# A change to a kernel

A Trainium2 kernel in raw Bass. Each change is traced through the code before it is run; then its result is given, and at the end why.

## The inputs

The reference program's inputs, by name, type and shape:

~~~text
L0_attn_hidden_states: float32 [2, 1024, 1024]
L0_attn_Wqkv: float32 [3072, 1024]
L0_attn_q_ln_w: float32 [1024]
L0_attn_q_ln_b: float32 [1024]
L0_attn_k_ln_w: float32 [1024]
L0_attn_k_ln_b: float32 [1024]
L0_attn_Wout: float32 [1024, 1024]
L0_ffn_weight_real: float32 [1024, 1024]
L0_ffn_bias: float32 [1024]
~~~

## The kernel

This version passes the check below. Parts that the changes do not touch are left out, as marked.

~~~python
from contextlib import ExitStack
import concourse.bass as bass
from concourse import mybir
F32, F16, BF16, U16 = mybir.dt.float32, mybir.dt.float16, mybir.dt.bfloat16, mybir.dt.uint16
ALU = mybir.AluOpType
ACT = mybir.ActivationFunctionType
AX = mybir.AxisListType.X
P = 128
BATCH, SEQ, DM = 2, 1024, 1024
HEADS, DH = 32, 32
TOK = BATCH * SEQ
NT = TOK // P
KT = DM // P
QT = SEQ // P
HALF = 512
# ... lines 16 to 19 left out
VW = 2 * DH + 1
# ... lines 21 to 25 left out
def stored(j):
    return 16 * j + 16
def tile_loop(eng, step):
    step(0, 0, 0, first=True)
    with eng.Fori(0, NT // 2 - 1) as it:
# ... lines 31 to 33 left out
def staggered_loop(eng, step):
    for t in range(2):
        step(t, t, 0, t)
    with eng.Fori(1, NT // 2 - 1) as it:
# ... lines 38 to 41 left out
def build_program(nc, x, wqkv_t, wout_t, wffn_t, ffn_bias, q_w, q_b, k_w, k_b,
                  ident_h, ident_b, mask_nat, mask_tr, q_extra, k_extra, out):
    q_scr = nc.dram_tensor("q_scr", [HEADS, 2 * DH, TOK], F16, kind="Internal").ap()
    k_scr = nc.dram_tensor("k_scr", [HEADS, 2 * DH, TOK], F16, kind="Internal").ap()
    raw_scr = nc.dram_tensor("raw_scr", [NT, P, HEADS, VW], F32, kind="Internal").ap()
    v_scr = nc.dram_tensor("v_scr", [NT, P, HEADS * VW], F16, kind="Internal").ap()
    base_scr = nc.dram_tensor("base_scr", [NT, P, DM], F32, kind="Internal").ap()
    ctx = ExitStack()
    with ctx:
        WORDS = 52864
        arena = ctx.enter_context(nc.sbuf_tensor("arena", [P, WORDS], F32))
        small = ctx.enter_context(nc.sbuf_tensor("small", [P, 288], F32))
        def f32(at, n):
            return arena[:, at:at + n]
        def f16(at, n):
            return arena[:, at:at + n // 2].bitcast(F16)
        at = 0
        idh = f16(at, P); at += P // 2
        idb = arena[:, at:at + P // 2].bitcast(BF16); at += P // 2
        mnat = arena[:, at:at + P // 2].bitcast(BF16); at += P // 2
        mtr = arena[:, at:at + P // 2].bitcast(BF16); at += P // 2
# ... lines 63 to 74 stand in the diff
        xh = [f16(split_at + s * DM, DM) for s in range(2)]
        xl = [f16(split_at + s * DM + DM // 2, DM) for s in range(2)]
        qhl = [f16(split_at + s * DM, 2 * DM).rearrange("p (h s d) -> p h s d", h=HEADS, s=2)
# ... lines 78 to 83 stand in the diff
        alpha = f32(vst_at, DM)
        vst = [f16(vst_at + s * HEADS * VW // 2, HEADS * VW).rearrange("p (h c) -> p h c", h=HEADS)
               for s in range(2)]; at += HEADS * VW
        ln_at = at
        ln_w = {"q": f32(at, DM), "k": f32(at + DM, DM)}; at += 2 * DM
        ln_b = {"q": f32(at, DM), "k": f32(at + DM, DM)}; at += 2 * DM
        assert at <= WORDS, at
        XNT_AT, W0_AT, W1_AT = START, START + KT * TOK, START + KT * TOK + KT * DM
        VTILE = HEADS * VW // 2
# ... lines 93 to 103 stand in the diff
        ph = [v.bitcast(BF16)[:, 1:2 * PCOLS:2] for v in p32]
        pl = [f16(v + PCOLS, PCOLS) for v in p_at]
# ... lines 106 to 129 stand in the diff
        var_eps = [small[:, 28 + s:29 + s] for s in range(2)]
        rs = [small[:, 30 + s:31 + s] for s in range(2)]
        nb = [small[:, 32 + s:33 + s] for s in range(2)]
        expo, eps_x, eps_qk, plus_sx, minus_sx = (small[:, c:c + 1] for c in range(44, 49))
        plain = [small[:, 49 + s:50 + s] for s in range(2)]
        minus = [small[:, 51 + s:52 + s] for s in range(2)]
        negm = [small[:, 56 + 8 * s:64 + 8 * s].bitcast(F16) for s in range(2)]
        rrow = [small[:, 72 + P // 2 * s:72 + P // 2 * (s + 1)].bitcast(F16) for s in range(2)]
        recc = [small[:, 200 + HEADS * s:200 + HEADS * (s + 1)] for s in range(2)]
        ps = ctx.enter_context(nc.psum_tensor("ps", [P, 8, HALF], F32))
        def banks(b, n):
            return ps[:, b:b + n, :].rearrange("p b n -> p (b n)")
        def bank16(b):
            return ps[:, b, :].bitcast(F16)
        def sem(name):
            return ctx.enter_context(nc.semaphore(name))
        const_ld = sem("const_ld")
        bc_ld = sem("bc_ld")
        bias_ld = sem("bias_ld")
        wf_ld = [sem(f"wf_ld{j}") for j in range(KT)]
        x_ld = [sem(f"x_ld{s}") for s in range(2)]
# ... lines 151 to 153 left out
        v_st = [sem(f"v_st{s}") for s in range(2)]
        v_ld = [sem(f"v_ld{b}") for b in range(BATCH)]
# ... lines 156 to 159 left out
        raw_ld = [sem(f"raw_ld{s}") for s in range(2)]
        base_ld = [sem(f"base_ld{s}") for s in range(2)]
        out_st = [sem(f"out_st{s}") for s in range(2)]
        setup = sem("setup")
        ones_set = sem("ones_set")
        alpha_set = sem("alpha_set")
        nb_part = sem("nb_part")
        w_hi = sem("w_hi")
# ... lines 168 to 174 stand in the diff
        ve_done = sem("ve_done")
        pow_done = sem("pow_done")
        rstd_done = sem("rstd_done")
        xn_done = sem("xn_done")
        xh_done = sem("xh_done")
        xl_done = sem("xl_done")
        xt_done = sem("xt_done")
        xth_out = sem("xth_out")
        xtl_out = sem("xtl_out")
        mm_done = sem("mm_done")
# ... lines 185 to 199 left out
        plp_done = sem("plp_done")
        plv_done = sem("plv_done")
# ... lines 202 to 215 left out
        w_src = [None, wqkv_t[:, 0:DM], wqkv_t[:, DM:2 * DM], wqkv_t[:, 2 * DM:3 * DM], wout_t]
        F, Q, K, V, WO = range(5)
        LNQ = {Q: "q", K: "k"}
        STEPS = 2 * HEADS
        NAT = [[(0, 0, P, 0), (1, 0, 2 * P, P)], [(2, 0, 3 * P, 0)], [(3, 0, 4 * P, 0)]]
        for i in range(4, QT):
            NAT += [[(i, 0, HALF, 0)], [(i, HALF, P * (i + 1) - HALF, 0)]]
        NB = len(NAT) + 1
        SC = []
        for t in range(QT):
            SC += [(t, max(q0, P * t), q0 + HALF - max(q0, P * t))
                   for q0 in range(P * t // HALF * HALF, SEQ, HALF)]
        NS = len(SC)
        LAST_SC = [max(c for c, x in enumerate(SC) if x[0] == t) for t in range(QT)]
        RB = 3
# ... lines 231 to 236 stand in the diff
            return c if n[1] == 0 else c - 1 + (c >= ROW_AT)
        def row_item(n):
            return NB - 1 if n[1] == STEPS - 1 else NB + ROW_AT - 1
        def step_no(n, per_step=1, more=0):
            return n[0] * (4 * per_step) + (n[1] * per_step + more)
        block = ctx.enter_context(nc.Block())
        @block.sync
        def _(sp):
            def load_x(t, p, j):
                sp.wait_ge(xn_done, slot_free(t))
                sp.dma_start(xc[p], x[bass.ds(t * P, P), :]).then_inc(x_ld[p], 16)
            def load_w(blk, t, p, j):
                sp.wait_ge(w_hi, slot_free(t + NT * (blk - 1)))
                sp.wait_ge(w_lo, slot_free(t + NT * (blk - 1)))
                sp.dma_start(stage[p], w_src[blk][bass.ds(j * P, P), p * HALF:(p + 1) * HALF])\
                  .then_inc(w_ld[p], 16)
            def store_base(t, p):
                sp.wait_ge(mm_out, ready(t))
                sp.dma_start(base_scr[bass.ds(t, 1), :, :].rearrange("o p n -> p (o n)"), fb[p])\
                  .then_inc(base_st[p], 16)
            for t in range(2):
                load_x(t, t, 0)
            for dst, src in ((idh, ident_h), (idb.bitcast(U16), ident_b), (mnat.bitcast(U16), mask_nat),
                             (mtr.bitcast(U16), mask_tr)):
# ... lines 261 to 283 stand in the diff
                        load_w(blk, j * 2 + p, p, j)
            def store_v(t, p):
                sp.wait_ge(vl_done, ready(t))
                sp.dma_start(v_scr[bass.ds(t, 1), :, :].rearrange("o p n -> p (o n)"),
                             vst[p].rearrange("p h c -> p (h c)")).then_inc(v_st[p], 16)
            def load_head(n):
                s, b, h = n[1] % STACKS, n[1] % 2, n[0] * 2 + n[1] // 2
                toks = slice(b * SEQ, (b + 1) * SEQ)
                sp.wait_ge(st_done, step_no(n, NS, NS))
                hq = q_scr[bass.ds(h, 1), :, toks].rearrange("o r t -> (o r) t")
                hk = k_scr[bass.ds(h, 1), :, toks].rearrange("o r t -> (o r) t")
                ex = k_extra[bass.ds(h, 1), :, :].rearrange("o r t -> (o r) t")
# ... lines 296 to 301 left out
            def load_row(n):
                sp.wait_ge(nat_out, step_no(n, NB, ready(row_item(n), RB)))
                sp.dma_start(qs[n[1] % STACKS][0:1, :], rrow[n[1] % 2][0:QT, :])\
                  .then_inc(r_ld[n[1] % 2], 16)
            def store_raw(n, half):
                b, h = n[1] % 2, n[0] * 2 + n[1] // 2
                tile = b * QT + 4 * half
                sp.wait_ge(raw_out, step_no(n, 2, ready(half)))
                sp.dma_start(raw_scr[tile:tile + 4, :, bass.ds(h, 1), :]
                             .rearrange("i p o c -> p i (o c)"),
                             raw[half].rearrange("p (i c) -> p i c", c=VW)).then_inc(raw_st[half], 16)
            def load_v(t, n):
                sp.dma_start(f16(v_at[t], n * HEADS * VW).rearrange("p (t c) -> p t c", t=n),
                             v_scr[t:t + n].rearrange("t p c -> p t c")).then_inc(v_ld[t // QT], 16)
            for t in range(2):
                load_w(WO, t, t, 0)
            for s in range(2):
                sp.wait_ge(t_st[s], stored(NT))
            for s in range(STACKS):
                sp.dma_start(ks[s][0:DH], q_extra).then_inc(extra_ld, 16)
                sp.dma_start(qs[s][0:DH], q_extra).then_inc(extra_ld, 16)
            sp.wait_ge(extra_ld, 16 * 2 * STACKS)
# ... lines 324 to 338 stand in the diff
            for s in range(2):
                sp.wait_ge(v_st[s], stored(NT // 2))
            load_v(QT, 4)
            load_v(QT + 4, 3)
            load_v(NT - 1, 1)
            def four_steps(i):
                for r in range(4):
# ... lines 346 to 349 left out
            with sp.Fori(0, STEPS // 4 - 1) as i:
                four_steps(i)
            for n in range(STEPS - 4, STEPS - 1):
                if n < STEPS - 2:
# ... lines 354 to 356 left out
            def load_tile(t, p):
                sp.wait_ge(osum_done, slot_free(t))
                sp.wait_ge(recc_done, slot_free(t))
                sp.dma_start(rawc[p].rearrange("p h c -> p (h c)"),
                             raw_scr[bass.ds(t, 1), :, :, :].rearrange("o p h c -> p (o h c)"))\
                  .then_inc(raw_ld[p], 16)
            def load_base(t, p):
                sp.wait_ge(c_out, slot_free(t))
                sp.dma_start(basec[p], base_scr[bass.ds(t, 1), :, :].rearrange("o p n -> p (o n)"))\
                  .then_inc(base_ld[p], 16)
                sp.dma_start(xres[p], x[bass.ds(t * P, P), :]).then_inc(base_ld[p], 16)
            def store_out(t, p):
                sp.wait_ge(c_out, ready(t))
                sp.dma_start(out[bass.ds(t * P, P), :], outc[p]).then_inc(out_st[p], 16)
            sp.wait_ge(pv_done, 2 * (STEPS - 1) + 4)
            for half in range(2):
                sp.wait_ge(raw_st[half], stored(STEPS - 1))
            for t in range(2):
                load_tile(t, t)
            sp.dma_start(bias, ffn_bias.partition_broadcast(P)).then_inc(bias_ld, 16)
            for half in range(2):
                store_raw((0, STEPS - 1), half)
            for t in range(2):
                load_base(t, t)
            for half in range(2):
                sp.wait_ge(raw_st[half], stored(STEPS))
            def c_step(t, p, last=False):
                if not last:
# ... lines 385 to 388 left out
            with sp.Fori(1, NT // 2 - 1) as j:
# ... lines 390 to 392 left out
            c_step(NT - 1, 1, last=True)
            for p in range(2):
                store_out(NT - 2 + p, p)
            for p in range(2):
                sp.wait_ge(out_st[p], stored(NT // 2))
        @block.gpsimd
        def _(pool):
# ... lines 400 to 405 left out
            def variance_plus(g, p, eps):
                pool.wait_ge(stats, ready(g))
                nc.gpsimd.tensor_tensor(var_eps[p], mv[p][:, 1:2], eps, ALU.add).then_inc(ve_done, 1)
                pool.wait_ge(ve_done, g + 1)
            def f_step(t, p):
                variance_plus(t, p, eps_x)
                nc.gpsimd.tensor_tensor(plain[p], var_eps[p], expo, ALU.pow).then_inc(pow_done, 1)
                pool.wait_ge(pow_done, t + 1)
                pool.wait_ge(xn_done, slot_free(t))
                nc.gpsimd.tensor_tensor(minus[p], plain[p], minus_sx, ALU.mult)
                nc.gpsimd.tensor_tensor(rs[p], plain[p], plus_sx, ALU.mult).then_inc(nb_part, 1)
                pool.wait_ge(nb_part, t + 1)
# ... lines 418 to 429 stand in the diff
            for blk in (Q, K):
                def qk_step(t, p, j, first=False):
                    g, q = t + NT * blk, t + NT * (blk - 1)
                    variance_plus(g, p, eps_qk)
                    pool.wait_ge(u_done, slot_free(q))
                    nc.gpsimd.tensor_tensor(rs[p], var_eps[p], expo, ALU.pow).then_inc(rstd_done, 1)
                    pool.wait_ge(hi_done, ready(q))
                    nc.gpsimd.tensor_tensor(qhl[p][:, :, 1, :],
                                            u[p].rearrange("p (h d) -> p h d", h=HEADS),
                                            qhl[p][:, :, 0, :], ALU.subtract).then_inc(lo_done, 1)
                tile_loop(pool, qk_step)
            for s in range(2):
                pool.wait_ge(base_st[s], stored(NT // 2))
            for s in range(2):
# ... lines 444 to 458 stand in the diff
                nc.gpsimd.tensor_tensor(basec[p], basec[p], bias, ALU.add).then_inc(resid_done, 1)
            def c_step(t, p, j, first=False):
                pool.wait_ge(osum_done, ready(t))
                pool.wait_ge(recc_done, ready(t))
                o = oc[p].rearrange("p (h d) -> p h d", h=HEADS)
                nc.gpsimd.tensor_tensor(o, o, recc[p].rearrange("p (h o) -> p h o", o=1)
# ... lines 465 to 471 stand in the diff
        def _(act):
            for s in (w_hi, xn_done, xh_done, xth_out, hi_done, qt_out, vh_done, raw_out,
                      oh_done, oth_out):
                act.sem_inc(s, RING)
            act.sem_inc(exp_done, RB)
            for s in (*t_st, *v_st, *raw_st):
                act.sem_inc(s, 16)
            def split_hi(blk, t, p, j):
                act.wait_ge(w_ld[p], j * 16 + (16 * KT * (blk - 1) + 16))
                nc.scalar.activation(wsl[blk % 2][:, bass.ds(j, 1), 0, p * HALF:(p + 1) * HALF]
                                     .rearrange("p o n -> p (o n)"), stage[p], ACT.Copy, scale=SW)\
# ... lines 483 to 489 stand in the diff
                act.wait_ge(x_ld[p], j * 16 + 16)
                act.wait_ge(rstd_done, ready(t))
                act.wait_ge(xl_done, slot_free(t))
                nc.scalar.activation(u[p], xc[p], ACT.Identity, bias=nb[p], scale=rs[p])\
                  .then_inc(xn_done, 1)
                act.wait_ge(xn_done, ready(t))
                act.wait_ge(xt_done, slot_free(t))
# ... lines 497 to 507 stand in the diff
                for p in range(2):
                    xt_high(j * 2 + p - 1, 1 - p)
                    split_hi(Q, j * 2 + p, p, j)
                    normalize_x(j * 2 + p, p, j)
            xt_high(NT - 1, 1)
            def turn_out(scr, q, t, p, stores):
                act.wait_ge(qt_done, ready(q))
                act.wait_ge(t_st[p], stored(stores))
                half = HEADS // 4
                for c in range(2):
                    ins = nc.scalar.activation(
                        tbuf[p][:, c * half:(c + 1) * half, :],
                        bank16(4 + 2 * p + c).rearrange("p (j t) -> p j t", t=P), ACT.Copy)
                ins.then_inc(qt_out, 1)
                act.wait_ge(qt_out, ready(q))
                dst = scr.rearrange("h r t -> (h r) t").rearrange("(j p) t -> p j t", p=P)
                act.dma_start(dst[:, :, bass.ds(t * P, P)], tbuf[p]).then_inc(t_st[p], 16)
            for s in range(2):
                act.wait_ge(base_st[s], stored(NT // 2))
            for blk in (Q, K):
                act.wait_ge(mm_done, NT * blk)
                def qk_step(t, p, j, first=False):
                    q = t + NT * (blk - 1)
                    split_hi(blk + 1, t, p, j)
                    if not first:
                        before = (j if p else j - 1) + NT // 2 * (blk - 1)
                        turn_out({Q: q_scr, K: k_scr}[blk], q - 1, t - 1, 1 - p, before)
# ... lines 535 to 542 left out
            act.wait_ge(mm_done, NT * V)
            act.wait_ge(ones_v, 2)
            def v_step(t, p, j, first=False):
                split_hi(WO, t, p, j)
                if first:
                    turn_out(k_scr, 2 * NT - 1, NT - 1, 1, NT - 1)
                act.wait_ge(mm_out, ready(t + NT * V))
                act.wait_ge(v_st[p], stored(j))
# ... lines 551 to 553 left out
            def exps(n, c):
                p = n[1] % 2
                t, q0, w = SC[c]
                act.wait_ge(st_done, step_no(n, NS, c + 1 + STACKS * NS))
                if c == 0:
                    act.wait_ge(pv_done, step_no(n, 2, 2))
                at = OFF[t] + q0 - P * t
                nc.scalar.activation(p32[p][:, at:at + w], ps[:, SCB[c % RB], q0 % HALF:q0 % HALF + w],
                                     ACT.Exp, scale=SCALE).then_inc(exp_done, 1)
            def raw_copy(n, half):
                act.wait_ge(pv_done, step_no(n, 2, half + 5))
                act.wait_ge(raw_st[half], step_no(n, 16, 16))
                nc.scalar.activation(raw[half], ps[:, PVB[half], 0:4 * VW], ACT.Copy)\
                  .then_inc(raw_out, 1)
            def b_step(n, first=False):
                for c in range(NS):
                    exps(n, c)
                    if c in (6, 11) and not first:
                        raw_copy((n[0], n[1] - 1), c // 11)
            act.wait_ge(mm_done, NT * 4)
            b_step((0, 0), first=True)
            b_step((0, 1))
            with act.Fori(0, STEPS // 4 - 1) as i:
                for r in range(4):
                    b_step((i, 2 + r))
            b_step((0, STEPS - 2))
            b_step((0, STEPS - 1))
            for half in range(2):
                raw_copy((0, STEPS - 1), half)
            def ot_high(t, p):
                act.wait_ge(ott_done, ready(t))
                act.wait_ge(c_done, slot_free(t))
                nc.scalar.activation(ot[p][:, :, 0, :],
                                     bank16(4 + 2 * p).rearrange("p (k t) -> p k t", k=KT),
# ... lines 588 to 597 left out
        def _(dve):
# ... lines 599 to 604 left out
            nc.vector.memset(ones, 1.0).then_inc(ones_set, 1)
            def split_lo(blk, t, p, j):
                dve.wait_ge(w_hi, ready(t + NT * (blk - 1)))
                part = [wsl[blk % 2][:, bass.ds(j, 1), s, p * HALF:(p + 1) * HALF]
# ... lines 609 to 611 left out
            def statistics(g, p, between):
                for c in range(2):
                    ins = nc.vector.bn_stats(bst[p][:, 6 * c:6 * c + 6], xc[p][:, c * HALF:(c + 1) * HALF])
                ins.then_inc(bn_part, 1)
                dve.wait_ge(bn_part, g + 1)
                dve.wait_ge(rstd_done, slot_free(g))
                between()
                nc.vector.bn_aggr(mv[p], bst[p]).then_inc(stats, 1)
            def f_out(t, p, j):
                dve.wait_ge(mm_done, t + 1)
                dve.wait_ge(base_st[p], stored(j))
# ... lines 623 to 629 stand in the diff
                dve.wait_ge(xh_done, ready(t))
                nc.vector.tensor_tensor(xl[p], u[p], xh[p], ALU.subtract).then_inc(xl_done, 1)
            def f_step(t, p, j, last=False):
                xt_low(t - 1, 1 - p)
                if last:
                    split_lo(Q, t, p, j)
                else:
                    dve.wait_ge(x_ld[1 - p], (j + p) * 16 + 16)
                    statistics(t + 1, 1 - p, lambda: split_lo(Q, t, p, j))
                x_low(t, p)
                f_out(t - 2, p, j - 1)
            for t in range(2):
                dve.wait_ge(x_ld[t], 16)
                statistics(t, t, lambda: None)
            for t in range(2):
                x_low(t, t)
            xt_low(0, 0)
            for j in range(KT):
# ... lines 648 to 655 stand in the diff
            nc.vector.tensor_scalar(alpha, banks(2, 2), 1.0 / (DM * SX), None, ALU.mult)\
              .then_inc(alpha_set, 1)
            dve.wait_ge(alpha_set, 1)
            with dve.Fori(1, NT // 2 - 1) as j:
                for p in range(2):
                    f_step(j * 2 + p, p, j)
            f_step(NT - 2, 0, NT // 2 - 1)
            f_step(NT - 1, 1, NT // 2 - 1, last=True)
# ... lines 664 to 666 left out
            def clipped(g, p):
                dve.wait_ge(mm_done, g + 1)
# ... lines 669 to 673 left out
            for blk in (Q, K):
                def qk_step(t, p, j, first=False):
# ... lines 676 to 679 left out
                    statistics(g, p, lambda: split_lo(blk + 1, t, p, j))
# ... lines 681 to 685 left out
                    nc.vector.scalar_tensor_tensor(u[p], u[p], rs[p], b, ALU.mult, ALU.add)\
                      .then_inc(u_done, 1)
                tile_loop(dve, qk_step)
            def maxima(n, c):
                p = n[1] % 2
                dve.wait_ge(nat_done, step_no(n, NB, nat_item(n, c) + 1))
                for i, key, width, col in NAT[c]:
                    at = i if key == 0 else i + 4
                    ins = nc.vector.tensor_reduce(negm[p][:, at:at + 1],
                                                  ps[:, NATB[nat_item(n, c) % RB], col:col + width],
                                                  AX, ALU.max, negate=True)
                ins.then_inc(nat_out, 1)
                if c == len(NAT) - 1:
                    dve.wait_ge(nat_out, step_no(n, NB, ready(nat_item(n, c), RB)))
                    nc.vector.tensor_tensor(negm[p][:, 4:8], negm[p][:, 4:8], negm[p][:, 8:12],
                                            ALU.min).then_inc(negm_done, 1)
            def row_out(n):
                p = n[1] % 2
                dve.wait_ge(nat_done, step_no(n, NB, row_item(n) + 1))
                dve.wait_ge(r_ld[p], n[0] * 32 + stored(n[1] // 2))
                nc.vector.tensor_copy(rrow[p][0:QT, :], bank16(NATB[row_item(n) % RB])[0:QT, 0:P])\
                  .then_inc(nat_out, 1)
            def v_step(t, p, j, edge):
# ... lines 709 to 717 left out
                clipped(t + NT * V, p)
                split_lo(WO, t, p, j)
# ... lines 720 to 723 left out
                  .then_inc(vl_done, 1)
            staggered_loop(dve, v_step)
            def low_part(n, t):
                p = n[1] % 2
                dve.wait_ge(exp_done, step_no(n, NS, ready(LAST_SC[t], RB)))
                cols = slice(OFF[t], OFF[t] + SEQ - P * t)
                nc.vector.tensor_tensor(pl[p][:, cols], p32[p][:, cols], ph[p][:, cols], ALU.subtract)\
                  .then_inc(plv_done, 1)
# ... lines 732 to 745 stand in the diff
                for r in range(4):
# ... lines 747 to 754 stand in the diff
                nc.vector.reciprocal(recc[p], rawc[p][:, :, 2 * DH:VW].rearrange("p h c -> p (h c)"))\
                  .then_inc(recc_done, 1)
                dve.wait_ge(ol_done, slot_free(t))
                nc.vector.tensor_tensor(oc[p].rearrange("p (h d) -> p h d", h=HEADS),
                                        rawc[p][:, :, 0:DH], rawc[p][:, :, DH:2 * DH], ALU.add)\
                  .then_inc(osum_done, 1)
            def c_out_step(t, p, j):
                dve.wait_ge(c_done, ready(t))
                dve.wait_ge(resid_done, ready(t))
                dve.wait_ge(out_st[p], stored(j))
                nc.vector.scalar_tensor_tensor(outc[p], banks(2 * p, 2), 1.0 / (SX * SW), basec[p],
                                               ALU.mult, ALU.add).then_inc(c_out, 1)
            def ot_low(t, p):
                dve.wait_ge(ott_done, ready(t))
                dve.wait_ge(c_done, slot_free(t))
                nc.vector.tensor_copy(ot[p][:, :, 1, :],
                                      bank16(5 + 2 * p).rearrange("p (k t) -> p k t", k=KT))\
# ... lines 772 to 787 left out
        def _(pe):
# ... lines 789 to 793 left out
            def turn_x(t, p):
# ... lines 795 to 797 left out
                for c, part in enumerate((xh[p], xl[p])):
                    for k in range(KT):
                        ins = nc.tensor.transpose(bank16(4 + 2 * p + c)[:, k * P:(k + 1) * P],
                                                  part[:, k * P:(k + 1) * P], idh)
                ins.then_inc(xt_done, 1)
            def product(dst, lhs, wparts, passes, between=None):
                order = [(a, b) for a in range(2) for b in range(2) if (a, b) in passes]
                for k in range(KT):
                    for a, b in order:
                        for c in range(2):
                            ins = nc.tensor.matmul(dst[c], lhs(k, a),
                                                   wparts[:, k, b, c * HALF:(c + 1) * HALF],
                                                   start=(k == 0 and (a, b) == order[0]),
                                                   stop=(k == KT - 1 and (a, b) == order[-1]))
                    if between and k < KT - 1:
                        between(k)
                return ins
            THREE = ((0, 0), (0, 1), (1, 0))
            TWO = ((0, 0), (1, 0))
# ... lines 817 to 823 stand in the diff
                pe.wait_ge(xtl_out, ready(t))
                block_product(F, t, p)
            for t in range(2):
                turn_x(t, t)
# ... lines 828 to 837 stand in the diff
            f_product(1, 1)
            with pe.Fori(1, NT // 2 - 1) as j:
                for p in range(2):
                    turn_x(j * 2 + p + 1, 1 - p)
                    f_product(j * 2 + p, p)
            turn_x(NT - 1, 1)
            f_product(NT - 2, 0)
            f_product(NT - 1, 1)
            def turn_qk(q, p):
                pe.wait_ge(lo_done, ready(q))
                pe.wait_ge(qt_out, slot_free(q))
                for m in range(HEADS // 2):
                    src = qhl[p][:, 2 * m:2 * m + 2, :, :].rearrange("p h s d -> p (h s d)")
                    ins = nc.tensor.transpose(bank16(4 + 2 * p + m // 8)[:, (m % 8) * P:(m % 8 + 1) * P],
                                              src, idh)
                ins.then_inc(qt_done, 1)
            for blk in (Q, K):
                pe.wait_ge(w_lo, ready(NT * blk - 1))
                def step(t, p, j, first=False):
                    block_product(blk, t, p)
                    if blk == K or not first:
                        turn_qk(t + (NT * (blk - 1) - 1), 1 - p)
                tile_loop(pe, step)
            def nat(n, c):
                s = n[1] % STACKS
                pe.wait_ge(nat_out, step_no(n, NB, slot_free(nat_item(n, c))))
                for i, key, width, col in NAT[c]:
                    dst = ps[:, NATB[nat_item(n, c) % RB], col:col + width]
                    diagonal = key + width == P * (i + 1)
                    ins = nc.tensor.matmul(dst, qs[s][:, i * P:(i + 1) * P], ks[s][:, key:key + width],
                                           start=True, stop=not diagonal)
                    if diagonal:
                        ins = nc.tensor.matmul(dst[:, width - P:width], idb, mnat, start=False, stop=True)
                ins.then_inc(nat_done, 1)
            def row(n):
                pe.wait_ge(negm_done, step_no(n) + 1)
                pe.wait_ge(nat_out, step_no(n, NB, slot_free(row_item(n))))
                nc.tensor.transpose(bank16(NATB[row_item(n) % RB])[0:QT, 0:P], negm[n[1] % 2][:, 0:QT], idh)\
# ... lines 876 to 878 left out
            pe.wait_ge(w_lo, ready(NT * V - 1))
            NAT_BESIDE = [[c for c in range(len(NAT)) if c * (KT - 1) // len(NAT) == k]
                          for k in range(KT)]
            def v_step(t, p, j, edge):
                if edge not in (NT - 2, NT - 1):
                    block_product(V, t, p)
# ... lines 885 to 897 left out
                block_product(V, t, p, between)
            staggered_loop(pe, v_step)
            def scores(n, c):
                s = n[1] % STACKS
                t, q0, w = SC[c]
                pe.wait_ge(exp_done, step_no(n, NS, slot_free(c)))
                dst = ps[:, SCB[c % RB], q0 % HALF:q0 % HALF + w]
                diagonal = q0 == P * t
                ins = nc.tensor.matmul(dst, ks[s][:, t * P:(t + 1) * P], qs[s][:, q0:q0 + w],
                                       start=True, stop=not diagonal)
                if diagonal:
                    ins = nc.tensor.matmul(dst[:, 0:P], idb, mtr, start=False, stop=True)
                ins.then_inc(st_done, 1)
# ... lines 911 to 919 stand in the diff
                for t in range(i + 1):
                    at = OFF[t] + P * (i - t)
                    rhs = vtile[b * QT + t][:, bass.ds(h, 1), :].rearrange("p o c -> p (o c)")
                    for part in (ph[p], pl[p]):
                        ins = nc.tensor.matmul(dst, part[:, at:at + P], rhs,
                                               start=(t == 0 and part is ph[p]),
                                               stop=(t == i and part is pl[p]))
                if i % 4 == 3:
                    ins.then_inc(pv_done, 1)
            PV_AFTER = {1: 0, 2: 1, 3: 2, 4: 3, 6: 4, 8: 5, 9: 6, 10: 7}
            def b_step(n, first=False, last=False, final=False):
                nxt, prv = (n[0], n[1] + 2), (n[0], n[1] - 1)
                pe.wait_ge(r_ld[n[1] % 2], n[0] * 32 + stored(n[1] // 2 + 1))
                if not last:
                    head_loaded(nxt)
                for c in range(NS):
                    scores(n, c)
                    if c == ROW_AT and not final:
                        row((n[0], n[1] + 1))
                    if c < len(NAT) and not last:
                        nat(nxt, c)
                    if c in PV_AFTER and not first:
# ... lines 942 to 948 stand in the diff
                for r in range(4):
                    b_step((i, 2 + r))
            b_step((0, STEPS - 2), last=True)
            b_step((0, STEPS - 1), last=True, final=True)
            for i in range(QT):
                with_v((0, STEPS - 1), i)
            def turn_o(t, p):
# ... lines 956 to 958 left out
                for c, part in enumerate((oh[p], ol[p])):
                    for k in range(KT):
                        ins = nc.tensor.transpose(bank16(4 + 2 * p + c)[:, k * P:(k + 1) * P],
                                                  part[:, k * P:(k + 1) * P], idh)
                ins.then_inc(ott_done, 1)
            def out_product(t, p):
# ... lines 965 to 967 left out
                product([ps[:, 2 * p + c, :] for c in range(2)], lambda k, a: ot[p][:, k, a, :],
                        wo, THREE).then_inc(c_done, 1)
            def c_step(t, p, j, edge):
                turn_o(t, p)
                if edge == 1:
                    pe.wait_ge(raw_out, ready(2 * STEPS - 1))
                if edge != 0:
                    out_product(t - 1, 1 - p)
            pe.wait_ge(exp_done, ready(NS * STEPS - 1, RB))
            pe.wait_ge(nat_out, ready(NB * STEPS - 1, RB))
# ... lines 978 to 999 left out
def kernel(**inputs):
# ... lines 1001 to 1005 left out
    arrays = {
        "x": a["L0_attn_hidden_states"].reshape(TOK, DM),
# ... lines 1008 to 1018 left out
    out = nc.dram_tensor("out_dram", (TOK, DM), F32, kind="ExternalOutput").ap()
# ... lines 1020 to 1022 left out
~~~

## The check

Each version is built for the chip and then run in the instruction-level simulator with its race detector on. The run must end, and the outputs must be finite and agree with the reference within bounds. A version can fail by a data race, a semaphore race, a deadlock, NaN or inf, wrong values, a read of memory that it has not written, or a refusal by the build. The simulator fills memory that was never written with NaN and refuses most reads of bytes that still belong to an earlier tile. The race detector takes semaphore waits and drains, with what follows from them, as order. Queue order serves between TensorE's matmuls and transposes, except in the row-tile case below; on another engine it does not order a compute instruction's write after an earlier compute instruction's read, whatever the distance. It also counts as data races, when nothing orders them, two engines on one PSUM bank and 32-partition quadrant, reads included; two matmuls from different row tiles of one tiling mode into one bank and quadrant; and two Pool instructions in which different Q7 cores both read or both write the same 16 partitions, the cores being counted from each operand's start partition. A wait on an engine's compute instruction covers its earlier compute instructions. Most reads of SBUF or PSUM bytes last written under another tensor's name are refused, padding included.

## Change 1, to the kernel above

~~~diff
--- before.py
+++ after.py
@@ -63,12 +63,13 @@
         ones = f32(at, P); at += P
         START = at
         at = START
-        xnt = f16(at, KT * 2 * TOK).rearrange("p (k s t) -> p k s t", k=KT, s=2); at += KT * TOK
+        xnt = f16(at, KT * 2 * TOK).rearrange("p (t k s c) -> p t k s c", t=NT, k=KT, s=2)
+        at += KT * TOK
         wsl = [f16(at + s * KT * DM, KT * 2 * DM).rearrange("p (k s n) -> p k s n", k=KT, s=2)
                for s in range(2)]; at += 2 * KT * DM
         wf = [f32(START + KT * TOK + KT * DM + j * DM, DM) for j in range(KT)]
         stage = [f32(at + s * HALF, HALF) for s in range(2)]; at += 2 * HALF
-        asum = f32(at, DM); at += DM
+        asum = [f32(at, DM)]; at += DM
         xc = [f32(at + s * DM, DM) for s in range(2)]; at += 2 * DM
         u = [f32(at + s * DM, DM) for s in range(2)]; at += 2 * DM
         split_at = at
@@ -78,6 +79,7 @@
                for s in range(2)]; at += 2 * DM
         turn_at = at
         fb = [f32(turn_at + s * DM, DM) for s in range(2)]
+        asum += [f32(turn_at + 2 * DM, DM)]
         tbuf = [f16(turn_at + s * DM, 2 * DM).rearrange("p (j t) -> p j t", j=HEADS // 2)
                 for s in range(2)]; at += 4 * DM
         vst_at = at
@@ -93,11 +95,11 @@
         PCOLS = sum(SEQ - P * t for t in range(QT))
         OFF = [sum(SEQ - P * s for s in range(t)) for t in range(QT)]
         PWORDS = PCOLS + PCOLS // 2
-        v_at = [XNT_AT + t * VTILE for t in range(QT)]
-        p_at = [XNT_AT + QT * VTILE, W1_AT]
-        assert p_at[0] + PWORDS <= W0_AT and PWORDS <= KT * DM
+        p_at = [XNT_AT + QT * DM, W1_AT]
         low_at = W1_AT + KT * DM
+        v_at = [XNT_AT + t * VTILE for t in range(QT - 1)] + [ln_at + VTILE]
         v_at += [low_at + t * VTILE for t in range(QT - 1)] + [ln_at]
+        assert (QT - 1) * VTILE <= QT * DM and PWORDS <= QT * DM and PWORDS <= KT * DM
         assert low_at + (QT - 1) * VTILE <= turn_at
         vtile = [f16(v, HEADS * VW).rearrange("p (h c) -> p h c", h=HEADS) for v in v_at]
         p32 = [f32(v, PCOLS) for v in p_at]
@@ -106,24 +108,21 @@
         STACKS = 4
         qs = [f16(turn_at + s * SEQ // 2, SEQ) for s in range(STACKS)]
         ks = [f16(turn_at + (STACKS + s) * SEQ // 2, SEQ) for s in range(STACKS)]
-        raw = [f32(ln_at + VTILE + s * 4 * VW, 4 * VW) for s in range(2)]
-        assert VTILE + 8 * VW <= 4 * DM
+        raw = [f32(ln_at + 2 * VTILE + s * 4 * VW, 4 * VW) for s in range(2)]
+        assert 2 * VTILE + 8 * VW + DM <= 4 * DM
         at = XNT_AT
         rawc = [f32(at + s * HEADS * VW, HEADS * VW).rearrange("p (h c) -> p h c", h=HEADS)
                 for s in range(2)]; at += 2 * HEADS * VW
         oc = [f32(at + s * DM, DM) for s in range(2)]; at += 2 * DM
         oh = [f16(at + s * DM, DM) for s in range(2)]
         ol = [f16(at + s * DM + DM // 2, DM) for s in range(2)]; at += 2 * DM
-        assert at <= p_at[0]
-        at = p_at[0]
         ot = [f16(at + s * DM, 2 * DM).rearrange("p (k s t) -> p k s t", k=KT, s=2) for s in range(2)]
         at += 2 * DM
         basec = [f32(at + s * DM, DM) for s in range(2)]; at += 2 * DM
         outc = [f32(at + s * DM, DM) for s in range(2)]; at += 2 * DM
         assert at <= W0_AT
         xres = [f32(vst_at + s * DM, DM) for s in range(2)]
-        bias = f32(ln_at + VTILE + 8 * VW, DM)
-        assert VTILE + 8 * VW + DM <= 4 * DM
+        bias = f32(ln_at + 2 * VTILE + 8 * VW, DM)
         wo = wsl[0]
         bst = [small[:, 12 * s:12 * s + 12] for s in range(2)]
         mv = [small[:, 24 + 2 * s:26 + 2 * s] for s in range(2)]
@@ -168,7 +167,8 @@
         w_lo = sem("w_lo")
         sign_done = sem("sign_done")
         abs_done = sem("abs_done")
-        asum_done = sem("asum_done")
+        asump_done = sem("asump_done")
+        asumv_done = sem("asumv_done")
         alpha_sum = sem("alpha_sum")
         bn_part = sem("bn_part")
         stats = sem("stats")
@@ -231,6 +231,7 @@
         NATB, SCB, PVB = (4, 5, 6), (7, 0, 1), (2, 3)
         assert NB % RB == 0 and NS % RB == 0
         POOL_T, DVE_T = (0, 1, 2, 4), (3, 5, 6, 7)
+        POOL_END, DVE_END = (0, 3), (1, 2, 4, 5, 6, 7)
         SCALE = float(DH) ** -0.5
         ROW_AT = 5
         def nat_item(n, c):
@@ -261,23 +262,24 @@
                 sp.dma_start(dst, src).then_inc(const_ld, 16)
             for j in range(KT):
                 sp.dma_start(wf[j], wffn_t[j * P:(j + 1) * P, :]).then_inc(wf_ld[j], 16)
-            load_x(2, 0, 1)
+                if j == KT // 2 - 1:
+                    load_x(2, 0, 1)
             for t in range(2):
                 load_w(Q, t, t, 0)
             for dst, src in ((ln_w["q"], q_w), (ln_b["q"], q_b), (ln_w["k"], k_w), (ln_b["k"], k_b)):
                 sp.dma_start(dst, src.partition_broadcast(P)).then_inc(bc_ld, 16)
-            def f_step(t, p, j, last=False):
-                load_w(Q, t, p, j)
-                if not last:
-                    load_x(t + 1, 1 - p, j + p)
-                store_base(t - 2, p)
+            load_w(Q, 2, 0, 1)
+            load_x(3, 1, 1)
             with sp.Fori(1, NT // 2 - 1) as j:
-                for p in range(2):
-                    f_step(j * 2 + p, p, j)
-            f_step(NT - 2, 0, NT // 2 - 1)
-            f_step(NT - 1, 1, NT // 2 - 1, last=True)
-            for p in range(2):
-                store_base(NT - 2 + p, p)
+                load_w(Q, j * 2 + 1, 1, j)
+                load_x(j * 2 + 2, 0, j + 1)
+                store_base(j * 2 - 2, 0)
+                load_w(Q, j * 2 + 2, 0, j + 1)
+                load_x(j * 2 + 3, 1, j + 1)
+                store_base(j * 2 - 1, 1)
+            load_w(Q, NT - 1, 1, NT // 2 - 1)
+            for t in range(NT - 4, NT):
+                store_base(t, t % 2)
             for blk in (K, V):
                 with sp.Fori(0, NT // 2) as j:
                     for p in range(2):
@@ -324,15 +326,22 @@
             for r in range(STACKS):
                 load_head((0, r))
             store_v(0, 0)
-            with sp.Fori(1, NT // 2) as j:
+            with sp.Fori(1, QT // 2 + 1) as j:
+                for p in range(2):
+                    load_w(WO, j * 2 + p, p, j)
+                    store_v(j * 2 + p - 1, 1 - p)
+            sp.wait_ge(mm_done, NT * V + QT)
+            for s in range(2):
+                sp.wait_ge(v_st[s], stored(QT // 2))
+            load_v(0, 4)
+            load_v(4, 3)
+            load_v(QT - 1, 1)
+            with sp.Fori(QT // 2 + 1, NT // 2) as j:
                 for p in range(2):
                     load_w(WO, j * 2 + p, p, j)
                     store_v(j * 2 + p - 1, 1 - p)
             load_row((0, 0))
             store_v(NT - 1, 1)
-            sp.wait_ge(mm_done, NT * 4)
-            load_v(0, 4)
-            load_v(4, 4)
             load_row((0, 1))
             sp.wait_ge(w_lo, ready(NT * 4 - 1))
             sp.wait_ge(vl_done, ready(NT - 1))
@@ -418,12 +427,12 @@
                 nc.gpsimd.tensor_tensor(nb[p], mv[p][:, 0:1], minus[p], ALU.mult).then_inc(rstd_done, 1)
             for t in range(2):
                 f_step(t, t)
-            for j in range(1, KT):
+            for j in range(1, KT // 2):
                 pool.wait_ge(abs_done, j + 1)
                 if j > 1:
-                    pool.wait_ge(asum_done, j - 1)
-                nc.gpsimd.tensor_tensor(asum, wf[0] if j == 1 else asum, wf[j], ALU.add)\
-                  .then_inc(asum_done, 1)
+                    pool.wait_ge(asump_done, j - 1)
+                nc.gpsimd.tensor_tensor(asum[0], wf[0] if j == 1 else asum[0], wf[j], ALU.add)\
+                  .then_inc(asump_done, 1)
             with pool.Fori(1, NT // 2) as i:
                 for p in range(2):
                     f_step(i * 2 + p, p)
@@ -444,15 +453,18 @@
                 nc.gpsimd.memset(vst[s][:, :, 2 * DH:VW], 1.0).then_inc(ones_v, 1)
             def low_parts(n):
                 p = n[1] % 2
-                for t in POOL_T:
+                for t in POOL_END if n[1] >= STEPS - 2 else POOL_T:
                     pool.wait_ge(exp_done, step_no(n, NS, ready(LAST_SC[t], RB)))
                     cols = slice(OFF[t], OFF[t] + SEQ - P * t)
                     nc.gpsimd.tensor_tensor(pl[p][:, cols], p32[p][:, cols], ph[p][:, cols],
                                             ALU.subtract).then_inc(plp_done, 1)
-            with pool.Fori(0, STEPS // 4) as i:
+            with pool.Fori(0, STEPS // 4 - 1) as i:
                 for r in range(4):
                     low_parts((i, r))
+            for n in range(STEPS - 4, STEPS):
+                low_parts((0, n))
             def residual(t, p, j):
+                pool.wait_ge(bias_ld, 16)
                 pool.wait_ge(base_ld[p], j * 32 + 32)
                 nc.gpsimd.tensor_tensor(basec[p], basec[p], xres[p], ALU.add).then_inc(xres_done, 1)
                 pool.wait_ge(xres_done, t + 1)
@@ -465,7 +477,6 @@
                                         .broadcast_to([P, HEADS, DH]), ALU.mult).then_inc(o_done, 1)
                 if not first:
                     residual(t - 1, 1 - p, j if p else j - 1)
-            pool.wait_ge(bias_ld, 16)
             tile_loop(pool, c_step)
             residual(NT - 1, 1, NT // 2 - 1)
         @block.scalar
@@ -483,7 +494,7 @@
                   .then_inc(w_hi, 1)
             def xt_high(t, p):
                 act.wait_ge(xt_done, ready(t))
-                nc.scalar.activation(xnt[:, :, 0, bass.ds(t * P, P)],
+                nc.scalar.activation(xnt[:, bass.ds(t, 1), :, 0, :].rearrange("p o k c -> p (o k) c"),
                                      bank16(4 + 2 * p).rearrange("p (k t) -> p k t", k=KT), ACT.Copy)\
                   .then_inc(xth_out, 1)
             def normalize_x(t, p, j):
@@ -497,11 +508,12 @@
                 nc.scalar.activation(xh[p], u[p], ACT.Copy).then_inc(xh_done, 1)
             for t in range(2):
                 normalize_x(t, t, 0)
-            xt_high(0, 0)
             for j in range(KT):
                 act.wait_ge(wf_ld[j], 16)
                 nc.scalar.activation(wsl[F][:, j, 0, :], wf[j], ACT.Sign).then_inc(sign_done, 1)
-            act.wait_ge(asum_done, KT - 1)
+            xt_high(0, 0)
+            act.wait_ge(asump_done, KT // 2 - 1)
+            act.wait_ge(asumv_done, KT // 2 - 1)
             for t in range(2):
                 split_hi(Q, t, t, 0)
             with act.Fori(1, NT // 2) as j:
@@ -623,7 +635,7 @@
                 nc.vector.tensor_tensor(fb[p], banks(2 * p, 2), alpha, ALU.mult).then_inc(mm_out, 1)
             def xt_low(t, p):
                 dve.wait_ge(xt_done, ready(t))
-                nc.vector.tensor_copy(xnt[:, :, 1, bass.ds(t * P, P)],
+                nc.vector.tensor_copy(xnt[:, bass.ds(t, 1), :, 1, :].rearrange("p o k c -> p (o k) c"),
                                       bank16(5 + 2 * p).rearrange("p (k t) -> p k t", k=KT))\
                   .then_inc(xtl_out, 1)
             def x_low(t, p):
@@ -648,8 +660,15 @@
                 dve.wait_ge(sign_done, j + 1)
                 nc.vector.scalar_tensor_tensor(wf[j], wf[j], -1.0, wf[j], ALU.mult, ALU.max)\
                   .then_inc(abs_done, 1)
-            dve.wait_ge(x_ld[0], 32)
-            statistics(2, 0, lambda: None)
+                if j == KT // 2:
+                    dve.wait_ge(x_ld[0], 32)
+                    statistics(2, 0, lambda: None)
+            for j in range(KT // 2 + 1, KT):
+                dve.wait_ge(abs_done, j + 1)
+                if j > KT // 2 + 1:
+                    dve.wait_ge(asumv_done, j - KT // 2 - 1)
+                nc.vector.tensor_tensor(asum[1], wf[KT // 2] if j == KT // 2 + 1 else asum[1], wf[j],
+                                        ALU.add).then_inc(asumv_done, 1)
             for t in range(2):
                 split_lo(Q, t, t, 0)
             dve.wait_ge(alpha_sum, 1)
@@ -732,14 +751,17 @@
             LOW_BEFORE = {5: 5, 6: 6, 7: 7}
             def b_step(n, first=False, last=False, final=False):
                 for c in range(len(NAT)):
-                    if c in LOW_BEFORE and not first:
+                    if c in LOW_BEFORE and not first and not final:
                         low_part((n[0], n[1] - 1), LOW_BEFORE[c])
                     if c == ROW_AT and not final:
                         row_out((n[0], n[1] + 1))
                     if not last:
                         maxima((n[0], n[1] + 2), c)
-                    if c == 9:
+                    if c == 9 and not last:
                         low_part(n, DVE_T[0])
+                if last:
+                    for t in DVE_END:
+                        low_part(n, t)
             b_step((0, 0), first=True)
             b_step((0, 1))
             with dve.Fori(0, STEPS // 4 - 1) as i:
@@ -747,8 +769,6 @@
                     b_step((i, 2 + r))
             b_step((0, STEPS - 2), last=True)
             b_step((0, STEPS - 1), last=True, final=True)
-            for t in DVE_T[1:]:
-                low_part((0, STEPS - 1), t)
             def sums(t, p, j):
                 dve.wait_ge(raw_ld[p], j * 16 + 16)
                 dve.wait_ge(o_done, slot_free(t))
@@ -817,7 +837,7 @@
             def block_product(blk, t, p, between=None):
                 pe.wait_ge(mm_out, slot_free(t + NT * blk))
                 product([ps[:, 2 * p + c, :] for c in range(2)],
-                        lambda k, a: xnt[:, k, a, bass.ds(t * P, P)],
+                        lambda k, a: xnt[:, bass.ds(t, 1), k, a, :].rearrange("p o c -> p (o c)"),
                         wsl[blk % 2], TWO if blk == F else THREE, between).then_inc(mm_done, 1)
             def f_product(t, p):
                 pe.wait_ge(xth_out, ready(t))
@@ -828,10 +848,12 @@
             pe.wait_ge(sign_done, KT)
             f_product(0, 0)
             pe.wait_ge(ones_set, 1)
-            pe.wait_ge(asum_done, KT - 1)
+            pe.wait_ge(asump_done, KT // 2 - 1)
+            pe.wait_ge(asumv_done, KT // 2 - 1)
             for c in range(2):
-                ins = nc.tensor.matmul(ps[:, 2 + c, :], ones, asum[:, c * HALF:(c + 1) * HALF],
-                                       start=True, stop=True)
+                for s in range(2):
+                    ins = nc.tensor.matmul(ps[:, 2 + c, :], ones, asum[s][:, c * HALF:(c + 1) * HALF],
+                                           start=(s == 0), stop=(s == 1))
             ins.then_inc(alpha_sum, 1)
             turn_x(2, 0)
             pe.wait_ge(alpha_set, 1)
@@ -911,9 +933,13 @@
             def with_v(n, i):
                 p, b, h = n[1] % 2, n[1] % 2, n[0] * 2 + n[1] // 2
                 half = i // 4
-                for low_done, tiles in ((plp_done, POOL_T), (plv_done, DVE_T)):
+                end = n[1] >= STEPS - 2
+                for low_done, tiles in (((plp_done, POOL_END), (plv_done, DVE_END)) if end else
+                                        ((plp_done, POOL_T), (plv_done, DVE_T))):
                     if i in tiles:
-                        pe.wait_ge(low_done, step_no(n, 4, tiles.index(i) + 1))
+                        before = n[1] - (STEPS - 2) if end else 0
+                        pe.wait_ge(low_done, step_no((n[0], n[1] - before), 4,
+                                                     before * len(tiles) + tiles.index(i) + 1))
                 if i % 4 == 0:
                     pe.wait_ge(raw_out, step_no(n, 2, slot_free(half)))
                 dst = ps[:, PVB[half], (i % 4) * VW:(i % 4 + 1) * VW]
@@ -942,7 +968,7 @@
                         with_v(prv, PV_AFTER[c])
             pe.wait_ge(mm_out, ready(NT * 4 - 1))
             b_step((0, 0), first=True)
-            pe.wait_ge(v_ld[0], 16 * 2)
+            pe.wait_ge(v_ld[0], 16 * 3)
             b_step((0, 1))
             pe.wait_ge(v_ld[1], 16 * 3)
             with pe.Fori(0, STEPS // 4 - 1) as i:
~~~

### Trace

1. The diff, hunk by hunk.
   - `xnt` becomes tile-major `p t k s c`. `asum` becomes a list, its second half at `turn_at + 2 * DM`.
   - `p_at[0]`, `v_at`, `raw` and `bias` move. Phase C buffers are packed without the jump to `p_at[0]`.
   - `asum_done` splits into `asump_done` and `asumv_done`. `POOL_END` and `DVE_END` are new.
   - SP: `load_x(2)` goes among the `wf` loads, the F loop is rotated, and `load_v` of batch 0 moves into the V phase.
   - Pool: half the sum, new end tiles, and the `bias_ld` wait goes into `residual`.
   - ACT: `xt_high(0, 0)` comes after the signs, and there are two asum waits.
   - DVE: `statistics(2)` moves into the abs loop, the other half of the sum is added, and the low parts of the last two steps move.
   - PE: new `xnt` slice, four alpha matmuls, new `with_v` waits, and `v_ld[0]` is waited to 48.

2. Addresses in words. START = 384, W0_AT = 16768, W1_AT = 24960, low_at = 33152. Stage runs to 34176 and `asum[0]` to 35200. xc ends at 37248, u at 39296, split at 41344 = turn_at. `fb` and `tbuf` fill 41344..43392. `asum[1]` fills 43392..44416, so it is disjoint from both. vst_at = 45440, ln_at = 47520, end 51616 ≤ 52864. `qs`/`ks` cover `asum[1]` only after the `t_st` waits, long after alpha. Closed.

3. `xnt` access. One tile is 8·2·128 halves = 1024 words. The write `[:, ds(t,1), :, 0, :]` has strides o 2048 and k 256. With 8·256 = 2048, `(o k)` merges, giving [128, 8, 128] like the PSUM source. The PE slice merges a size-1 `o` with 128 contiguous `c`, and `wsl[...][:, bass.ds(j, 1), 0, ...]` already has that form. The stationary operand is 128 unit-step columns. `f_product` still waits `xth_out` and `xtl_out`. Closed.

4. Sums. Pool j = 1..3 waits `abs_done` 2, 3, 4 and `asump_done` 1, 2, so it ends at 3. DVE j = 5..7 waits `abs_done` 6, 7, 8 and, for j = 6, 7, `asumv_done` 1, 2, so it ends at 3. All of wf[0..7] is covered once. Can `split_hi(Q)` overwrite `wf` (which is `wsl[1]`) early? ACT waits both at `KT // 2 - 1` = 3, and `split_lo` follows `w_hi`. PE waits both too. Each bank 2+c gets start on s=0 and stop on s=1, one group at a time, so the zero-region rule in the Trainium skill's PSUM page is kept. `f_product(1, 1)` follows `alpha_set`.

5. Early `statistics(2, 0)` after abs 4. It needs `x_ld[0]` = 32, and `load_x(2)` waits only for `xn_done` of tile 0. ACT gives that before any sign, so SP does not wait on `wf` in a circle. Is `bst[0]` overwritten while `bn_aggr` of tile 0 still reads? The chain stats → Pool → `rstd_done` → `xn_done` → x load → `x_ld` orders it. Pool needs only `abs_done` 4 before `f_step(2)`. The moved `xt_high(0, 0)` is needed first by `f_product(0, 0)`, which also wants all the signs.

6. Rotated SP loop. Before it: load_w 2, load_x 3. j=1: w3, x4, store 0, w4, x5, store 1. j=3: w7, x8, store 4, w8, x9, store 5. j=6: w13, x14, store 10, w14, x15, store 11. Then w15 and stores 12..15. Nothing is missing or doubled. Deadlock? Store k is preceded by w(k+3), which needs `split_lo(k+1)`, and by x(k+4), which needs normalize(k+2). Both need DVE only as far as `x_low(k+1)` in `f_step(k+1)`. Store k is first needed by `f_out(k+2)` inside `f_step(k+4)`. No cycle.

7. `load_v` in the V phase. The first loop j=1..4 issues WO loads 2..9 and stores 1..8, the second j=5..7 issues loads 10..15 and stores 9..14, then store 15. `mm_done` ≥ 48 + 8 means V tiles 0..7 are done. Those `xnt` tiles fill 384..8576, and v tiles 0..6 fill 384..7664. Tiles 8..15, still being read, start at 8576. Disjoint.

8. v tile 7 sits at 48560..49600, over `ln_w["k"]` and a little of `ln_b["q"]`. Does K-phase DVE still read them? SP waited earlier for `t_st[s]` at `stored(NT)`: every K transpose is stored, so every K normalisation is finished. Tile 15 is at 47520..48560, `raw` at 49600..50120, `bias` at 50120..51144. No overlap.

9. `v_st[0]` ≥ 80 while store 8 may be in flight: can its partial increments stand in for store 6? The DMA page of the Trainium skill warns of two DMAs sharing one semaphore. For tile 8, j=4, ACT runs `act.wait_ge(v_st[p], stored(j))` = 80 before writing `vst[0]`. Store 8 waits `vl_done` of tile 8. The DVE line joining `vh_done` to `vl_done` is left out; the low half needs the high half. So 80 stands before store 8 is issued. `v_st[1]` has exactly four stores (1, 3, 5, 7). Three loads give `v_ld[0]` = 48, as PE waits.

10. The removed `mm_done` wait at NT*4: batch 1 loads go to low_at and ln_at, after `w_lo` and `vl_done` of the last tile, which implies all products. ACT still waits `mm_done` 64 before writing `p32[0]` at 8576..13184.

11. Low parts at the end. Both counters stand at 248 after step 61. On DVE, step 61's tiles 5, 6, 7 are in b_step 62, since `not final` holds there. Step 62 adds Pool 2 and DVE 6 (250, 254), and step 63 the same (252, 260). PE for 62 waits 248 + index + 1. For 63, `before` = 1 gives 248 + len + index + 1. Tiles (0,3) and (1,2,4,5,6,7) cover 0..7 once. Pool loops i=0..14 for steps 0..59, then 60..63. Mid trip (7, 2) is below STEPS-2 and uses `POOL_T`.

12. Cycle at the end? DVE does `row_out` of 63 before its step-62 parts, so PE's `r_ld` wait is served. Those parts need only `exp_done` of 62, whose scores precede b_step 63. ACT's `raw_copy` of 62 comes after exps(63, 6), while PE makes half 0 after scores 4. No cycle.

13. Phase C packing. rawc 384..4544, oc to 6592, oh/ol to 8640, ot to 10688, basec to 12736, outc to 14784. `ol[1]` reaches 64 words into `p32[0]`. SP waits `pv_done` 130 before the first `load_tile`, so step 62 is finished, and with it batch 0's v tiles and every Pool and DVE read of `p32[0]`, since PE waited on all of them. Step 63 uses region 1 and batch 1 tiles. oc, oh and ot follow through `raw_ld`.

14. `bias_ld` now stands before the only use of `bias`. The first `c_step` is ordered by `osum_done`, itself after `raw_ld`.

15. No fault is met first, because none was found. The riskiest new access is the load of v tiles 0..7 over `xnt` and ln memory while V products run. `sp.wait_ge(mm_done, NT * V + QT)` closes it, with the tile-major layout and the earlier `t_st` waits. What remains uncertain is the left-out DVE V-step lines behind step 9. The forecast is a pass.

Verdict before the run: it passes the check (chance of passing: 90 in 100).

### Result

The version passed the check.

## Why change 1 passed

A near version failed with a data race:

~~~text
RaceCondition: Single-core race (core 0)
WRITE(arena) without proper synchronization with prior op READ(arena) which is PE instruction #66, but this WRITE is only synchronized with PE instructions through #32. The current op is SDMA packets on HWDGE queue of SP (qSPDynamicHW) engines 0,1,2,3,4,5,6,7,8,9,10,11,12,13,14,15 (#24 on engine 0).
Prior Instruction I-3024 :  PE Matmult out=[dt.float32@ps_set+1024:[[4096, 128], [1, 512]]] in=[dt.float32@arena_set+35200:[[52864, 128], [1, 512]], dt.float32@arena_set+256:[[52864, 128], [1, 128]]] start_tensor_calc=False stop_tensor_calc=True tile_size=(128, 128) tile_position=(0, 0) 
[cut]
~~~

From that version to this one:

~~~diff
--- before.py
+++ after.py
@@ -70,5 +70,5 @@
         wf = [f32(START + KT * TOK + KT * DM + j * DM, DM) for j in range(KT)]
         stage = [f32(at + s * HALF, HALF) for s in range(2)]; at += 2 * HALF
-        asum = [f32(at + s * DM, DM) for s in range(2)]; at += DM
+        asum = [f32(at, DM)]; at += DM
         xc = [f32(at + s * DM, DM) for s in range(2)]; at += 2 * DM
         u = [f32(at + s * DM, DM) for s in range(2)]; at += 2 * DM
@@ -80,4 +80,5 @@
         turn_at = at
         fb = [f32(turn_at + s * DM, DM) for s in range(2)]
+        asum += [f32(turn_at + 2 * DM, DM)]
         tbuf = [f16(turn_at + s * DM, 2 * DM).rearrange("p (j t) -> p j t", j=HEADS // 2)
                 for s in range(2)]; at += 4 * DM
~~~

The placement of `asum[1]` decides it. The passing code keeps `asum[0]` at words 34176..35200 and adds `asum += [f32(turn_at + 2 * DM, DM)]`, words 43392..44416: above `fb` and `tbuf` (41344..43392) and below `vst_at` = 45440. Only `ks` later covers it, and those loads follow the `t_st` waits.

The near version wrote `asum = [f32(at + s * DM, DM) for s in range(2)]; at += DM`. That is two buffers with room for one, so `asum[1]` began at 35200, which is `xc[0]`. The message shows exactly this: a PE matmul reading `arena_set+35200` with the ones at +256 (the s = 1, c = 0 alpha matmul), and an SP queue DMA writing there.

The write is likely `load_x` of tile 4. `load_x` waits only for `xn_done`. Through `xt_done` that reaches the 32 transposes of the first two `turn_x` calls, matching "through #32", and never the alpha matmul at #66.

The rule, from the check and the message, is that a write must be ordered after the earlier read of the same bytes. At 43392 no x load touches those bytes, so the weak wait is enough. The sums themselves are chained by `abs_done`, `asump_done` and `asumv_done`, and PE waits for 3 on each of the last two.

On a chip. No chip run of this version is shown, and a pass in the simulator leaves that open.

The trace in hindsight. The forecast was right. Step 2 decided it: it set out the words, with `asum[0]` to 35200, `xc` to 37248 and `asum[1]` at 43392..44416, so the near version's overlap is absent. Step 4 closed the order of the two half sums. Step 9 rested on the left-out DVE lines joining `vh_done` to `vl_done`; the pass shows no race there in the simulator. Step 15 called the `load_v` over `xnt` the riskiest access, while the near run failed at the `asum` placement, which step 2 had already closed.

To carry over. When one scratch buffer in a hand-laid arena becomes two, check that the offset grows by both or that the second lies in a range dead for its whole life. Then compare each overlapping loader's wait with the last reader.
